# Phase A of a routed-FFN kernel: token transpose and router score merged into one matmul per block, with the PSUM layout and semaphores that go with it

A Trainium2 kernel in raw Bass, reviewed for correctness before it was run.

## The reference

~~~python
import numpy as np
import jax
import jax.numpy as jnp
def _softmax(x, axis=-1):
    return jax.nn.softmax(x, axis=axis)
def _gelu(x):
    return jax.nn.gelu(x, approximate=True)
def _silu(x):
    return jax.nn.silu(x)
def _sigmoid(x):
    return jax.nn.sigmoid(x)
def _layernorm(x, axis=-1, eps=1e-05):
    m = jnp.mean(x, axis=axis, keepdims=True)
    v = jnp.var(x, axis=axis, keepdims=True)
    return (x - m) / jnp.sqrt(v + eps)
def _scatter_add(tgt, idx, src, axis=0):
    return tgt.at[idx].add(src)
def _segment_sum(src, seg, n):
    return jax.ops.segment_sum(src, seg, n)
kernel_name = 'mk_adaln_ffn_d1_seqx_r8_44cdf5'
def setup_inputs(seed: int=0):
    np.random.seed(seed)
    _w = jnp.asarray
    def _rec_inputs():
        import jax
        import jax.numpy as jnp
        _rk = jax.random.key(seed)
        x = -0.000125 + 0.9999 * jax.random.normal(jax.random.fold_in(_rk, 1), (32, 128, 128), jnp.float32)
        _lenS = 128 - jax.random.randint(jax.random.fold_in(_rk, 7), (32,), 0, max(1, 128 // 4) + 1, jnp.int32)
        _lenS2 = 128 - jax.random.randint(jax.random.fold_in(_rk, 8), (32,), 0, max(1, 128 // 4) + 1, jnp.int32)
        itok_B_0_15 = jax.random.randint(jax.random.fold_in(_rk, 11), (32,), 0, 16, jnp.int32)
        return (x, itok_B_0_15)
    x, itok_B_0_15 = _rec_inputs()
    def _L0_cond_setup():
        import jax, jax.numpy as jnp
        import numpy as np
        B, N, DIM = (32, 128, 128)
        HID = 512
        PART = 32
        OUT = 128
        SHARED = OUT - PART
        E = 16
        key = jax.random.key(seed)
        ks = jax.random.split(key, 8)
        s = 0.02
        return {'x': jax.random.normal(ks[0], (B, N, DIM), dtype=jnp.float32), 'indices': jax.random.randint(ks[1], (B,), 0, E, dtype=jnp.int64), 'fc1_w': jax.random.normal(ks[2], (HID, DIM), dtype=jnp.float32) * s, 'fc1_b': jnp.zeros((HID,), dtype=jnp.float32), 'fc2_w': jax.random.normal(ks[3], (SHARED, HID), dtype=jnp.float32) * s, 'fc2_b': jnp.zeros((SHARED,), dtype=jnp.float32), 'experts_w': jax.random.normal(ks[4], (E, PART, HID), dtype=jnp.float32) * s, 'experts_b': jnp.zeros((E, PART), dtype=jnp.float32)}
    _L0_cond_all = _L0_cond_setup()
    _L0_cond_in = {k: v for k, v in _L0_cond_all.items() if k in ('fc1_w', 'fc1_b', 'fc2_w', 'fc2_b', 'experts_w', 'experts_b')}
    del _L0_cond_all
    def _L0_ffn_setup():
        import jax, jax.numpy as jnp
        import numpy as np
        HIDDEN = 128
        NUM_EXPERTS = 8
        TOP_K = 2
        FFN = 512
        BATCH, SEQ = (4, 256)
        key = jax.random.key(seed)
        k_x, k_r, k_w1, k_w2 = jax.random.split(key, 4)
        x = jax.random.normal(k_x, (BATCH, SEQ, HIDDEN), dtype=jnp.float32)
        router_w = jax.random.normal(k_r, (NUM_EXPERTS, HIDDEN), dtype=jnp.float32) * (1.0 / np.sqrt(HIDDEN))
        lim = float(np.sqrt(6.0 / (FFN + HIDDEN)))
        expert_w1 = jax.random.uniform(k_w1, (NUM_EXPERTS, FFN, HIDDEN), dtype=jnp.float32, minval=-lim, maxval=lim)
        expert_w2 = jax.random.uniform(k_w2, (NUM_EXPERTS, HIDDEN, FFN), dtype=jnp.float32, minval=-lim, maxval=lim)
        return {'x': x, 'router_w': router_w, 'expert_w1': expert_w1, 'expert_w2': expert_w2}
    _L0_ffn_all = _L0_ffn_setup()
    _L0_ffn_in = {k: v for k, v in _L0_ffn_all.items() if k in ('router_w', 'expert_w1', 'expert_w2')}
    del _L0_ffn_all
    return {'x': x, 'itok_B_0_15': itok_B_0_15, 'L0_cond_fc1_w': _L0_cond_in['fc1_w'], 'L0_cond_fc1_b': _L0_cond_in['fc1_b'], 'L0_cond_fc2_w': _L0_cond_in['fc2_w'], 'L0_cond_fc2_b': _L0_cond_in['fc2_b'], 'L0_cond_experts_w': _L0_cond_in['experts_w'], 'L0_cond_experts_b': _L0_cond_in['experts_b'], 'L0_ffn_router_w': _L0_ffn_in['router_w'], 'L0_ffn_expert_w1': _L0_ffn_in['expert_w1'], 'L0_ffn_expert_w2': _L0_ffn_in['expert_w2']}
def reference(x, itok_B_0_15, L0_cond_fc1_w, L0_cond_fc1_b, L0_cond_fc2_w, L0_cond_fc2_b, L0_cond_experts_w, L0_cond_experts_b, L0_ffn_router_w, L0_ffn_expert_w1, L0_ffn_expert_w2):
    import jax
    import jax.numpy as jnp
    def _L0_cond_ref(x, indices, fc1_w, fc1_b, fc2_w, fc2_b, experts_w, experts_b):
        import jax, jax.numpy as jnp
        import numpy as np
        B, N, DIM = (32, 128, 128)
        HID = 512
        PART = 32
        OUT = 128
        SHARED = OUT - PART
        E = 16
        h = jax.nn.gelu(jnp.einsum('bnd,hd->bnh', x, fc1_w) + fc1_b, approximate=False)
        shared = jnp.einsum('bnh,sh->bns', h, fc2_w) + fc2_b
        We = experts_w[indices]
        be = experts_b[indices]
        expert_x = jnp.einsum('bnh,bph->bnp', h, We) + be[:, None, :]
        return jnp.concatenate([shared, expert_x], axis=-1)
    def _L0_ffn_ref(x, router_w, expert_w1, expert_w2):
        import jax, jax.numpy as jnp
        import numpy as np
        HIDDEN = 128
        NUM_EXPERTS = 8
        TOP_K = 2
        FFN = 512
        BATCH, SEQ = (4, 256)
        B, S, D = x.shape
        xf = x.reshape(-1, D)
        scores = xf @ router_w.T
        top_v, top_i = jax.lax.top_k(scores, TOP_K)
        routing_w = jax.nn.softmax(top_v, axis=-1)
        out = jnp.zeros_like(xf)
        for e in range(NUM_EXPERTS):
            w_e = jnp.sum(jnp.where(top_i == e, routing_w, 0.0), axis=-1)
            h = jax.nn.gelu(xf @ expert_w1[e].T, approximate=False)
            out = out + h @ expert_w2[e].T * w_e[:, None]
        return out.reshape(B, S, D)
    x = x + _L0_ffn_ref(_L0_cond_ref(x, itok_B_0_15, L0_cond_fc1_w, L0_cond_fc1_b, L0_cond_fc2_w, L0_cond_fc2_b, L0_cond_experts_w, L0_cond_experts_b), L0_ffn_router_w, L0_ffn_expert_w1, L0_ffn_expert_w2)
    return x
_drawn_inputs = setup_inputs
def setup_inputs(seed=0):
    import zlib
    import numpy as np
    out = dict(_drawn_inputs(seed))
    spreads = {'L0_cond_fc1_b': (0.0, 0.363),
     'L0_cond_fc2_b': (0.0, 0.297),
     'L0_cond_experts_b': (0.0, 0.307)}
    factors = {'L0_cond_experts_w': 3.286}
    for name, (base, spread) in spreads.items():
        noise = np.random.default_rng([zlib.crc32(name.encode()), seed]).standard_normal(out[name].shape)
        drawn = base * np.exp(spread * noise) if base else spread * noise
        out[name] = jnp.asarray(drawn.astype(out[name].dtype))
    for name, factor in factors.items():
        out[name] = (out[name] * factor).astype(out[name].dtype)
    return out
~~~

## The kernel before

This version passed the check below.

Parts that the change does not touch are left out, as marked.

~~~python
from contextlib import ExitStack
import concourse.bass as bass
from concourse import mybir
F32 = mybir.dt.float32
F32R = mybir.dt.float32r
BF16 = mybir.dt.bfloat16
I32 = mybir.dt.int32
ALU = mybir.AluOpType
ACT = mybir.ActivationFunctionType
AX = mybir.AxisListType.X
P = 128
SEQS = 32
TOKENS = SEQS * P
HID = 512
FB = HID // P
GB = FB // 2
PART = 32
SHARED = P - PART
CEXP = 16
EXP = 8
TOPK = 2
TILE = 512
RPT = TILE // P
CHUNKS = TOKENS // TILE
UNIT = TILE // 2
ROOM = TOKENS // UNIT + 1
MAXU = TOKENS // UNIT
FILL_UNIT = EXP * ROOM
LEAD = 8
NARROW = 8
WIDE = LEAD + NARROW
TILES = WIDE + NARROW
assert (TOPK * TOKENS + EXP * (UNIT - 1)) // UNIT <= 2 * WIDE + NARROW and NARROW >= EXP
ROW = P + 4
NO_ROW = 1 << 24
POOL_EXP = EXP // 2
LAG = 2
FIN_GROUP = 4
GROUPS = SEQS // FIN_GROUP
MISC_RANK, MISC_TOTAL = 64, 96
class Step:
    def __init__(self, pair, offset, lead=False):
        self.pair, self.offset, self.lead = pair, offset, lead
        self.value = 2 * pair + offset
        self.parity = offset % 2
        self.half = pair + offset // 2
    def __add__(self, d):
        return Step(self.pair, self.offset + d, self.lead)
    def __sub__(self, d):
# ... lines 50 to 78 left out
def run_tiles(eng, body):
    for s in range(LAG):
        body(Step(0, s))
    with eng.Fori(1, LEAD // 2 - 1) as i:
        body(Step(i, 0, lead=True))
        body(Step(i, 1, lead=True))
    for s in range(LEAD - 2, LEAD + LAG):
        body(Step(s // 2, s % 2))
# ... lines 87 to 99 left out
def build(nc, xT, x, itok, fc1T, fc1_b, fc2T, fc2_b, cexpT, cexp_b, routerT, w1T, w2T, out):
    assert LAG == 2
    slots = nc.dram_tensor("slots", ((FILL_UNIT + 2) * UNIT, ROW), F32, kind="Internal").ap()
    results = nc.dram_tensor("results", (TOPK * TOKENS, P), F32, kind="Internal").ap()
# ... lines 104 to 106 left out
    with ExitStack() as ctx:
        def sb(name, shape, dt=F32):
            return ctx.enter_context(nc.sbuf_tensor(name, shape, dt))
        def ps(name, shape):
            return ctx.enter_context(nc.psum_tensor(name, shape, F32))
        def sem(name):
            return ctx.enter_context(nc.semaphore(name))
# ... lines 114 to 116 left out
        fc2 = sb("fc2", [P, 2, FB, SHARED], F32R)
        cexp_raw = sb("cexp_raw", [P, 2, RPT, FB, PART])
        cexp = sb("cexp", [P, 2, 2, FB, RPT, PART], F32R)
        ffn_raw = sb("ffn_raw", [P, 2 * HID])
        ffn = sb("ffn", [P, EXP, 2, 2, HID], F32R)
        z_rows = ffn[:, :, :, :, :].rearrange("p e w h n -> p (e w h n)").bitcast(F32)[:, 0:GROUPS * TOPK * TILE]\
            .rearrange("p (g k n) -> p g k n", g=GROUPS, k=TOPK)
        w1 = sb("w1", [P, 2, 2, HID], F32R)
        w2 = sb("w2", [P, 2, 2, HID], F32R)
        router = sb("router", [P, EXP])
        fc1_bias = sb("fc1_bias", [P, FB])
        fc2_bias = sb("fc2_bias", [SHARED, 1])
        cexp_bias = sb("cexp_bias", [CEXP, PART])
        seq_bias = sb("seq_bias", [P, SEQS])
        x_raw = sb("x_raw", [P, 2, TILE])
        xs = sb("xs", [P, 2, 2, TILE], F32R)
        hid = sb("hid", [P, 2, GB * TILE])
        hs = sb("hs", [P, 2, 2, 2, GB * TILE], F32R)
        yT = sb("yT", [P, TILE])
        y_rows = sb("y_rows", [P, 2, TOPK, RPT, ROW])
        rows = sb("rows", [P, 2, RPT, P])
        picked = sb("picked", [P, 2, RPT, ROW])
        filler = sb("filler", [P, RPT, ROW])
        x_rows = sb("x_rows", [P, SEQS, P])
        pool_raw = x_rows[:, :, :].rearrange("p s d -> p (s d)").rearrange("p (e w n) -> p e w n", e=POOL_EXP, w=2)
        ident = sb("ident", [P, P])
        ones_b = sb("ones_b", [P, P], BF16)
        before = sb("before", [P, P], BF16)
        part_i = sb("part_i", [CEXP, 1], I32)
        part_f = sb("part_f", [CEXP, 1])
        exp_i = sb("exp_i", [P, EXP], I32)
        exp_f = sb("exp_f", [P, EXP])
        room_i = sb("room_i", [P, EXP], I32)
        room = sb("room", [P, EXP])
        fill_i = sb("fill_i", [P, MAXU], I32)
        fill = sb("fill", [P, MAXU])
        tile_i = sb("tile_i", [P, TILES], I32)
        tile_f = sb("tile_f", [P, TILES])
# ... lines 155 to 164 left out
        seq_hot = sb("seq_hot", [CEXP, SEQS])
        top = sb("top", [P, RPT, EXP])
        top_exp = sb("top_exp", [P, RPT, EXP], mybir.dt.uint32)
        chosen = sb("chosen", [P, RPT, TOPK, EXP], BF16)
        either = sb("either", [P, RPT, EXP], BF16)
# ... lines 170 to 200 left out
        where_i = sb("where_i", [P, TILES], I32)
        end_i = sb("end_i", [P, EXP], I32)
        back = sb("back", [P, TILES, RPT], I32)
        back_now = sb("back_now", [P, 2, RPT], I32)
        hp = ps("hp", [P, 2, GB * TILE])
        dn = ps("dn", [P, TILE])
        dx = ps("dx", [P, TILE])
        tr = ps("tr", [P, RPT, P])
        misc = ps("misc", [P, TILE])
        s_const = sem("s_const")
        s_constf = sem("s_constf")
        s_load = [sem(f"s_load{n}") for n in range(9)]
        s_xrows = sem("s_xrows")
        s_xin = [sem(f"s_xin{n}") for n in range(2)]
        s_cexp = [sem(f"s_cexp{n}") for n in range(2)]
        s_pool_w = [sem(f"s_pool_w{n}") for n in range(2)]
        s_pool_hi, s_pool_lo = sem("s_pool_hi"), sem("s_pool_lo")
        s_ffn, s_ffn_hi, s_ffn_lo = sem("s_ffn"), sem("s_ffn_hi"), sem("s_ffn_lo")
        s_fc_hi, s_fc_lo = sem("s_fc_hi"), sem("s_fc_lo")
# ... lines 220 to 240 left out
        class Counts:
            def __init__(self, tag, per_group, width):
# ... lines 243 to 248 left out
                self.hi = sem(tag + "hi")
                self.lo = sem(tag + "lo")
                self.down = sem(tag + "down")
                self.flat = sem(tag + "flat")
                self.flat2 = sem(tag + "flat2")
                self.turned = sem(tag + "turned")
                self.rows = sem(tag + "rows")
                self.rows2 = sem(tag + "rows2")
                self.tin = sem(tag + "tin")
                self.score = sem(tag + "score")
        A = Counts("a_", GB, lambda st: TILE)
        C = Counts("c_", 1, lambda st: st.blocks() * P)
        def by_block(k, st, group):
            width = k.width(st)
            if width == TILE:
                return group
            return group.rearrange("p (n t) -> p n t", t=TILE)[:, :, 0:width]
        def pe_up(pe, k, st, g, weight):
            wait(pe, k.gelu, 2 * k.per * (st.value - 1) + k.per * (g + 1))
            width = k.width(st)
            for n in range(GB):
# ... lines 270 to 272 left out
                for m, (w, v) in enumerate(passes):
                    mm = pe.matmul(dst, weight[:, w, cols], xs[:, st.parity, v, 0:width],
                                   start=m == 0, stop=m == len(passes) - 1)
                if k.per == GB or n == GB - 1:
                    mm.then_inc(k.up, 1)
        def pe_down(pe, k, st, g, products, last_inc, between=None):
            wait(pe, k.lo, 2 * st.value + g + 1)
            width = k.width(st)
            for dst, weight in products:
                for n in range(GB):
                    f = g * GB + n
                    for m, (w, v) in enumerate([(0, 1), (1, 0), (0, 0)]):
                        mm = pe.matmul(dst, weight(w, f), hs[:, st.parity, v, g, n * TILE:n * TILE + width],
                                       start=(f == 0 and m == 0), stop=(f == FB - 1 and m == 2))
                if between and dst is products[0][0]:
                    between()
            if last_inc:
                mm.then_inc(k.down, 1)
        def act_gelu(act, k, st, g, bias):
            wait(act, k.lo, 2 * (st.value - 1) + g + 1)
            n_per = GB // k.per
            for n in range(k.per):
                wait(act, k.up, 2 * k.per * st.value + k.per * g + n + 1)
                cols = slice(n * n_per * TILE, (n + 1) * n_per * TILE)
                if bias is None:
                    ins = act.activation(by_block(k, st, hid[:, g, :]), by_block(k, st, hp[:, g, :]), ACT.Gelu)
                else:
                    f = g * GB + n
                    ins = act.activation(hid[:, g, cols], hp[:, g, cols], ACT.Gelu, bias=bias[:, f:f + 1])
                ins.then_inc(k.gelu, 1)
        def act_high(act, k, st, g):
            wait(act, k.gelu, 2 * k.per * st.value + k.per * (g + 1))
            wait(act, k.down, st.value - 1)
            act.activation(by_block(k, st, hs[:, st.parity, 0, g, :]), by_block(k, st, hid[:, g, :]), ACT.Copy)\
               .then_inc(k.hi, 1)
        def act_hidden(act, k, st, g, bias):
# ... lines 309 to 317 left out
        def load_picked(eng, st, row):
            eng.dma_start(picked[:, st.parity, 0:st.blocks(), :].rearrange("p r w -> p (r w)"),
                         slots[bass.ds(row, st.blocks() * P), :].rearrange("(p r) w -> p (r w)", p=P))\
              .then_inc(s_pick[st.parity], 16)
# ... lines 322 to 331 left out
        def _(sp):
            sp.dma_start(x_raw[:, 0, :], xT[:, 0:TILE]).then_inc(s_xin[0], 16)
            sp.dma_start(fc1_raw[:, :], fc1T).then_inc(s_load[1], 16)
            sp.dma_start(fc1_bias[:, :], fc1_b).then_inc(s_load[2], 16)
            sp.dma_start(fc2_raw[:, :, :], fc2T).then_inc(s_load[3], 16)
            sp.dma_start(x_raw[:, 1, :], xT[:, TILE:2 * TILE]).then_inc(s_xin[1], 16)
            sp.dma_start(itok_row[:, :], itok).then_inc(s_load[0], 16)
            sp.dma_start(itok_all[:, :], itok.to_broadcast((CEXP, SEQS))).then_inc(s_load[5], 16)
            sp.dma_start(cexp_bias[:, :], cexp_b).then_inc(s_load[6], 16)
            sp.dma_start(fc2_bias[:, :], fc2_b).then_inc(s_load[4], 16)
            sp.dma_start(router[:, :], routerT).then_inc(s_load[7], 16)
            def load_x(st):
                c, u = st.value, st.parity
                wait(sp, A.xlo, c - 1)
                sp.dma_start(x_raw[:, u, :], xT[:, bass.ds(c * TILE, TILE)]).then_inc(s_xin[u], 16)
            def load_cexp(st):
                c, u = st.value, st.parity
                wait(sp, s_clo, c - 1)
                sp.wait_ge(s_load[0], 16)
                sp.sem_inc(s_sp_go, 1)
                for r in range(RPT):
# ... lines 353 to 414 left out
                sp.wait_ge(s_fin, g + 1)
                sp.dma_start(out_store[:, g * FIN_GROUP:(g + 1) * FIN_GROUP, :],
                             z_rows[:, g, 0, :].rearrange("p (s d) -> p s d", d=P)).then_inc(s_out, 16)
            sp.wait_ge(s_out, 16 * GROUPS)
        @block_ctx.gpsimd
        def _(pool):
            pool.sem_inc(s_yfree, 2)
            pool.sem_inc(s_zfree, 2)
            pool.memset(ones_f[:, :], 1.0).then_inc(s_const, 1)
            pool.memset(ident[:, :], 1.0).then_inc(s_const, 1)
            pool.memset(before[:, :], 1.0).then_inc(s_const, 1)
            pool.memset(ones_b[:, :], 1.0).then_inc(s_const, 1)
            pool.memset(filler[:, :, :], 0.0).then_inc(s_filler, 1)
            pool.memset(y_rows[:, :, :, :, P:ROW], 0.0).then_inc(s_const, 1)
            pool.iota(part_i[:, :], [[0, 1]], base=0, channel_multiplier=1).then_inc(s_const, 1)
            pool.iota(exp_i[:, :], [[1, EXP]], base=0, channel_multiplier=0).then_inc(s_const, 1)
            pool.iota(room_i[:, :], [[ROOM * UNIT, EXP]], base=0, channel_multiplier=0).then_inc(s_const, 1)
            pool.iota(fill_i[:, :], [[UNIT, MAXU]], base=0, channel_multiplier=0).then_inc(s_const, 1)
            for n, entries in enumerate((slice(0, WIDE), slice(WIDE, TILES))):
                size = entries.stop - entries.start
                pool.iota(tile_i[:, entries], [[1, size]], base=0, channel_multiplier=0).then_inc(s_const, 1)
                pool.iota(units_i[:, entries], [[2 - n, size]], base=0, channel_multiplier=0).then_inc(s_const, 1)
            pool.iota(carry_i[:, :, :], [[0, EXP], [1, RPT + 1]], base=0, channel_multiplier=0)\
                .then_inc(s_const, 1)
            pool.iota(result_row[:, :, :, :], [[RPT, CHUNKS], [TOKENS, TOPK], [1, RPT]], base=0,
                      channel_multiplier=SEQS).then_inc(s_const, 1)
            pool.wait_ge(s_const, 15)
            pool.affine_select(out=ident[:, :], in_=ident[:, :], compare_op=ALU.is_equal, fill=0.0,
                               base=0, pattern=[[-1, P]], channel_multiplier=1).then_inc(s_const, 1)
            pool.affine_select(out=before[:, :], in_=before[:, :], compare_op=ALU.is_gt, fill=0.0,
                               base=0, pattern=[[1, P]], channel_multiplier=-1).then_inc(s_const, 1)
            pool.wait_ge(s_filler, 1)
            pool.memset(filler[:, :, P:P + 1].bitcast(I32), NO_ROW).then_inc(s_filler, 1)
            with pool.Fori(0, POOL_EXP) as e:
                hi = ffn[:, bass.ds(e, 1), :, 0, :].rearrange("p e w n -> p (e w) n")
                lo = ffn[:, bass.ds(e, 1), :, 1, :].rearrange("p e w n -> p (e w) n")
                raw = pool_raw[:, bass.ds(e, 1), :, :].rearrange("p e w n -> p (e w) n")
# ... lines 452 to 457 left out
            def spread(st):
                c, u = st.value, st.parity
                wait(pool, A.rows, c + 1)
                wait(pool, A.rows2, c + 1)
                wait(pool, s_slot, c + 1)
                pool.sem_inc(s_go, 1)
                for r in range(RPT):
# ... lines 465 to 467 left out
                    for k in range(TOPK):
                        n = r * TOPK + k
                        pool.indirect_dma_start(
                            out=slots, out_offset=bass.IndirectOffsetOnAxis(ap=slot[:, u, n:n + 1], axis=0),
                            in_=y_rows[:, u, k, r, :], in_offset=None).then_inc(s_spread[u], 16)
            run_pairs(pool, CHUNKS, spread)
            def send_back(st):
                t, u = st.value, st.parity
                wait(pool, C.rows, t + 1)
                blocks = st.blocks()
                pool.tensor_copy(back_now[:, u, 0:blocks], back[:, bass.ds(t, 1), 0:blocks].rearrange("p t r -> p (t r)"))\
# ... lines 479 to 481 left out
                for r in range(st.blocks()):
# ... lines 483 to 485 left out
                    pool.indirect_dma_start(
                        out=results, out_offset=bass.IndirectOffsetOnAxis(ap=back_now[:, u, r:r + 1], axis=0),
                        in_=rows[:, u, r, :], in_offset=None,
                        bounds_check=TOPK * TOKENS - 1, oob_is_err=False).then_inc(s_zout[u], 16)
            send_back(Step(0, 0))
            send_back(Step(0, 1))
            with pool.Fori(1, LEAD // 2) as i:
                send_back(Step(i, 0, lead=True))
                send_back(Step(i, 1, lead=True))
            send_back(Step(LEAD // 2, 0))
            send_back(Step(LEAD // 2, 1))
# ... lines 497 to 507 left out
        def _(act):
            act.wait_ge(s_const, 1)
            act.activation(warm[:, :], ones_f[:, 0:1], ACT.Gelu)
            act.wait_ge(s_load[1], 16)
            act.activation(fc1[:, 0, :], fc1_raw[:, :], ACT.Copy).then_inc(s_fc_hi, 1)
            def split_x(st):
                wait(act, s_xin[st.parity], 16 * st.half + 16)
                act.activation(xs[:, st.parity, 0, :], x_raw[:, st.parity, :], ACT.Copy).then_inc(A.xhi, 1)
            split_x(Step(0, 0))
            act.wait_ge(s_load[3], 16)
            act.activation(fc2[:, 0, :, :], fc2_raw[:, :, :], ACT.Copy).then_inc(s_fc_hi, 1)
            act.wait_ge(s_load[2], 16)
            def staged_high(h):
                wait(act, s_pool_w[h], 32)
                for e in range(h * POOL_EXP // 2, (h + 1) * POOL_EXP // 2):
                    act.activation(ffn[:, e, :, 0, :], pool_raw[:, e, :, :], ACT.Copy).then_inc(s_pool_hi, 1)
            def step_a(st):
                if st.is_step(0):
                    split_x(st + 1)
                if st.within(CHUNKS):
                    act_gelu(act, A, st, 0, fc1_bias)
                if (st - 2).within(CHUNKS):
                    done = st - 2
                    wait(act, A.turned, done.value + 1)
                    wait(act, A.rows, done.value + 1)
                    act.activation(y_rows[:, done.parity, 1, :, 0:P], tr[:, :, :], ACT.Copy)\
                       .then_inc(A.rows2, 1)
                if st.within(CHUNKS):
                    if (st + 1).within(CHUNKS) and not st.is_step(0):
                        split_x(st + 1)
                    if st.is_step(0):
                        act_high(act, A, st, 0)
                    wait(act, s_cexp[st.parity], 16 * RPT * (st.half + 1))
                    act.activation(cexp[:, st.parity, 0, :, :, :],
                                   cexp_raw[:, st.parity, :, :, :].rearrange("p r f c -> p f r c"),
                                   ACT.Copy).then_inc(s_chi, 1)
                    if not st.is_step(0):
                        act_high(act, A, st, 0)
                    if st.parity == 1:
                        wait(act, s_ffn, 32 * (st.half + 1))
                        act.activation(ffn[:, bass.ds(POOL_EXP + st.half, 1), :, 0, :]
                                       .rearrange("p e w n -> p (e w) n"),
                                       ffn_raw[:, :].rearrange("p (w n) -> p w n", w=2), ACT.Copy)\
                           .then_inc(s_ffn_hi, 1)
                    act_hidden(act, A, st, 1, fc1_bias)
                if (st - 1).within(CHUNKS):
                    c = (st - 1).value
                    wait(act, A.down, c + 1)
                    wait(act, A.score, c)
                    act.activation(yT[0:SHARED, :], dn[0:SHARED, :], ACT.Identity, bias=fc2_bias[:, 0:1])\
                       .then_inc(A.flat2, 1)
                    if st.is_step(1):
                        for h in range(2):
                            staged_high(h)
            act.wait_ge(s_load[4], 16)
            run_steps(act, CHUNKS, step_a)
            write_fillers(act, range(EXP // 2, EXP))
            act.wait_ge(s_gap, 1)
            act.activation(egap[:, :], gap[:, :], ACT.Exp).then_inc(s_exp, 1)
            act.activation(warm[:, :], ones_f[:, 0:1], ACT.Gelu)
            def split_picked(st):
                wait(act, C.tin, st.value + 1)
                width = C.width(st)
                act.activation(xs[:, st.parity, 0, 0:width], dx[:, 0:width], ACT.Copy).then_inc(C.xhi, 1)
            def step_c(st):
                if (st + 2).within(TILES):
# ... lines 574 to 585 left out
            def scale_second(g):
                act.wait_ge(s_z[g], 16 * TOPK)
                z1 = z_rows[:, g, 1, :].rearrange("p (s d) -> p s d", d=P)
                for r in range(FIN_GROUP):
                    ins = act.activation(z1[:, r, :], z1[:, r, :], ACT.Copy,
                                         scale=gate[:, 1, g * FIN_GROUP + r:g * FIN_GROUP + r + 1])
                ins.then_inc(s_second, 1)
            for g in range(GROUPS):
                scale_second(g)
        @block_ctx.vector
        def _(dve):
            links = [0]
            def link(ins):
                links[0] += 1
                ins.then_inc(s_chain, 1)
                dve.wait_ge(s_chain, links[0])
            dve.wait_ge(s_fc_hi, 1)
# ... lines 603 to 608 left out
            split_x(Step(0, 0))
            dve.wait_ge(s_const, 17)
            dve.tensor_copy(part_f[:, :], part_i[:, :])
            dve.tensor_copy(exp_f[:, :], exp_i[:, :])
            dve.tensor_copy(room[:, :], room_i[:, :])
            dve.tensor_copy(run[:, :, 0], room_i[:, :])
            dve.tensor_copy(fill[:, :], fill_i[:, :])
            dve.tensor_copy(tile_f[:, :], tile_i[:, :])
            dve.tensor_copy(units_f[:, :], units_i[:, :])
            dve.tensor_scalar(wide_run[:, :], carry_i[:, :, :].rearrange("p e r -> p (e r)")[:, 0:EXP + 1], 0.0,
                              None, ALU.mult)
            dve.tensor_scalar(carry[:, :, :], carry_i[:, :, :], 1.0, None, ALU.min)
            dve.wait_ge(s_load[5], 16)
            link(dve.tensor_copy(itok_f[:, :], itok_all[:, :]))
            dve.tensor_scalar(seq_hot[:, :], itok_f[:, :], part_f[:, 0:1], None, ALU.is_equal)\
               .then_inc(s_hot, 1)
            dve.wait_ge(s_fc_hi, 2)
            dve.tensor_tensor(fc2[:, 1, :, :], fc2_raw[:, :, :], fc2[:, 0, :, :].bitcast(F32), ALU.subtract)\
               .then_inc(s_fc_lo, 1)
            LINKS = 8
            def linker(c):
                n = [0]
                def link_c(ins):
                    n[0] += 1
                    ins.then_inc(s_route, 1)
                    wait(dve, s_route, LINKS * c + n[0])
                return link_c, n
            def choose(st, link_c):
                dve.sem_inc(s_dve_go, 1)
                for r in range(RPT):
                    ins = dve.max(top[:, r, :], misc[:, r * EXP:(r + 1) * EXP])
                link_c(ins)
                dve.sem_inc(s_dve_go, 1)
                for r in range(RPT):
                    ins = dve.max_index(top_exp[:, r, :], top[:, r, :], misc[:, r * EXP:(r + 1) * EXP])
                link_c(ins)
                seqs = bass.ds(st.value * RPT, RPT)
                dve.tensor_tensor(gap[:, seqs], top[:, :, 1], top[:, :, 0], ALU.subtract)
                link_c(dve.tensor_tensor(
                    chosen[:, :, :, :], exp_f[:, :].unsqueeze(1).unsqueeze(1).to_broadcast((P, RPT, TOPK, EXP)),
                    top_exp[:, :, 0:TOPK].unsqueeze(3).to_broadcast((P, RPT, TOPK, EXP)), ALU.is_equal))
                dve.tensor_tensor(either[:, :, :], chosen[:, :, 0, :], chosen[:, :, 1, :], ALU.add)\
                   .then_inc(s_either, 1)
            def place_pairs(st, link_c):
                wait(dve, s_ranked, st.value + 1)
                link_c(dve.tensor_copy(run[:, :, 1:RPT + 1],
                                       misc[:, MISC_TOTAL:MISC_TOTAL + RPT * EXP]
                                       .rearrange("p (r e) -> p e r", e=EXP)))
                link_c(dve.tensor_tensor_scan(base[:, :, :].rearrange("p e r -> p (e r)"),
# ... lines 658 to 661 left out
                link_c(dve.tensor_tensor(place[:, :, :], base[:, :, 0:RPT].rearrange("p e r -> p r e"),
                                         misc[:, MISC_RANK:MISC_RANK + RPT * EXP]
                                         .rearrange("p (r e) -> p r e", e=EXP), ALU.add))
                link_c(dve.tensor_tensor(place_c[:, :, :, :],
# ... lines 666 to 670 left out
            def step_a(st):
                done = st - 2
                link_c, n = linker(done.value)
                if done.within(CHUNKS):
                    wait(dve, A.turned, done.value + 1)
                    wait(dve, s_yfree, done.value + 1)
                    dve.tensor_copy(y_rows[:, done.parity, :, :, P:P + 1].bitcast(I32)
                                    .rearrange("p k r w -> p (k r w)"),
                                    result_row[:, bass.ds(done.value, 1), :, :].rearrange("p c k r -> p (c k r)"))
                    dve.tensor_copy(y_rows[:, done.parity, 0, :, 0:P], tr[:, :, :]).then_inc(A.rows, 1)
                    wait(dve, A.score, done.value + 1)
                    choose(done, link_c)
                if st.within(CHUNKS):
                    if (st + 1).within(CHUNKS):
                        split_x(st + 1)
                    if st.is_step(0):
                        dve_hidden(dve, A, st, 0)
                    wait(dve, s_chi, st.value + 1)
                    dve.tensor_tensor(cexp[:, st.parity, 1, :, :, :],
                                      cexp_raw[:, st.parity, :, :, :].rearrange("p r f c -> p f r c"),
                                      cexp[:, st.parity, 0, :, :, :].bitcast(F32), ALU.subtract)\
                       .then_inc(s_clo, 1)
                if done.within(CHUNKS):
                    place_pairs(done, link_c)
                    assert n[0] == LINKS
                if st.within(CHUNKS):
# ... lines 697 to 703 left out
                                          ffn[:, e, :, 0, :].rearrange("p e w n -> p (e w) n").bitcast(F32),
                                          ALU.subtract).then_inc(s_ffn_lo, 1)
                if st.is_step(1):
                    dve.wait_ge(s_bias, 1)
                    dve.tensor_copy(seq_bias[SHARED:P, :], misc[SHARED:P, 0:SEQS]).then_inc(s_biasc, 1)
                    dve.wait_ge(s_biasc, 1)
                if (st - 1).within(CHUNKS):
                    c = (st - 1).value
                    wait(dve, A.down, c + 1)
                    wait(dve, A.score, c)
                    for r in range(RPT):
                        ins = dve.tensor_scalar(yT[SHARED:P, r * P:(r + 1) * P],
                                                dx[r * PART:(r + 1) * PART, r * P:(r + 1) * P],
                                                seq_bias[SHARED:P, bass.ds(c * RPT + r, 1)], None, ALU.add)
                    ins.then_inc(A.flat, 1)
                if st.within(CHUNKS):
                    dve_hidden(dve, A, st, 1)
            run_steps(dve, CHUNKS, step_a)
            dve.sem_inc(s_gap, 1)
# ... lines 723 to 725 left out
            link(dve.tensor_tensor(over[:, :, :], count[:, :].unsqueeze(2).to_broadcast((P, EXP, MAXU)),
                                   fill[:, :].unsqueeze(1).to_broadcast((P, EXP, MAXU)), ALU.is_gt))
            dve.tensor_reduce(units[:, :], over[:, :, :], AX, ALU.add)
            link(dve.tensor_reduce(pairs_of[:, :],
# ... lines 730 to 732 left out
            link(dve.scalar_tensor_tensor(wide_max[:, :], pairs_left[:, :], float(WIDE), pairs_of[:, :],
                                          ALU.add, ALU.min))
            link(dve.tensor_scalar(wide_run[:, 0:EXP], wide_max[:, :], 0.0, None, ALU.max))
            link(dve.scalar_tensor_tensor(odd[:, :], wide_run[:, 0:EXP], -2.0, units[:, :], ALU.mult, ALU.add))
            link(dve.tensor_tensor_scan(odd_upto[:, :], ones_f[:, :], odd[:, :], 0.0, ALU.mult, ALU.add))
# ... lines 738 to 769 left out
            def step_c(st):
                if (st - 2).within(TILES):
                    done = st - 2
                    wait(dve, C.turned, done.value + 1)
                    wait(dve, s_zfree, done.value + 1)
                    blocks = done.blocks()
                    dve.tensor_copy(rows[:, done.parity, 0:blocks, :], tr[:, 0:blocks, :]).then_inc(C.rows, 1)
                if st.within(TILES):
                    if (st + 1).within(TILES):
                        split_picked(st + 1)
                    dve_hidden(dve, C, st, 0)
                if (st - 1).within(TILES):
                    wait(dve, C.down, st.value)
                    wait(dve, C.turned, st.value - 1)
                    width = C.width(st - 1)
                    dve.tensor_copy(yT[:, 0:width], dn[:, 0:width]).then_inc(C.flat, 1)
                if st.within(TILES):
                    dve_hidden(dve, C, st, 1)
# ... lines 788 to 790 left out
            def finish(g):
                dve.wait_ge(s_z[g], 16 * TOPK)
                z0 = z_rows[:, g, 0, :].rearrange("p (s d) -> p s d", d=P)
                for r in range(FIN_GROUP):
                    s = g * FIN_GROUP + r
                    ins = dve.scalar_tensor_tensor(z0[:, r, :], z0[:, r, :], gate[:, 0, s:s + 1], x_rows[:, s, :],
                                                   ALU.mult, ALU.add)
                ins.then_inc(s_half, 1)
            for g in range(GROUPS):
                finish(g)
        @block_ctx.tensor
        def _(pe):
            def step_a(st):
                if st.is_step(1):
                    setup()
                if st.within(CHUNKS):
                    wait(pe, A.xlo, st.value + 1)
                    pe_up(pe, A, st, 0, fc1)
                if (st - 2).within(CHUNKS):
                    c = (st - 2).value
                    wait(pe, A.flat, c + 1)
                    wait(pe, A.flat2, c + 1)
                    wait(pe, A.rows2, c)
                    for r in range(RPT):
                        mm = pe.transpose(tr[:, r, :], yT[:, r * P:(r + 1) * P], ident[:, :])
                    mm.then_inc(A.turned, 1)
                    for r in range(RPT):
                        mm = pe.matmul(misc[:, r * EXP:(r + 1) * EXP], yT[:, r * P:(r + 1) * P],
                                       router[:, :], start=True, stop=True)
                    mm.then_inc(A.score, 1)
                prev = st - 1
                def down(g, last, between=None):
                    if prev.within(CHUNKS):
                        u = prev.parity
                        pe_down(pe, A, prev, g,
                                [(dn[0:SHARED, :], lambda w, f: fc2[:, w, f, :]),
                                 (dx[:, :], lambda w, f: cexp[:, u, w, f, :, :].rearrange("p r c -> p (r c)"))],
                                last, between)
                if prev.within(CHUNKS):
# ... lines 830 to 832 left out
                def rank():
                    wait(pe, s_either, st.value - 1)
                    pairs = either[:, :, :].rearrange("p r e -> p (r e)")
                    pe.matmul(misc[:, MISC_RANK:MISC_RANK + RPT * EXP], before[:, :], pairs,
                              start=True, stop=True)
                    pe.matmul(misc[:, MISC_TOTAL:MISC_TOTAL + RPT * EXP], ones_b[:, :], pairs,
                              start=True, stop=True).then_inc(s_ranked, 1)
                if st.within(CHUNKS):
                    down(0, False)
                    if (st - 2).within(CHUNKS):
                        rank()
                    pe_up(pe, A, st, 1, fc1)
                    down(1, True)
                else:
                    down(0, False, between=rank)
                    if not prev.within(CHUNKS):
                        rank()
                    down(1, True)
            def setup():
                pe.wait_ge(s_load[6], 16)
                pe.wait_ge(s_hot, 1)
                pe.matmul(misc[SHARED:P, 0:SEQS], cexp_bias[:, :], seq_hot[:, :], start=True, stop=True)\
                  .then_inc(s_bias, 1)
                pe.wait_ge(s_load[7], 16)
                pe.wait_ge(s_const, 17)
                pe.wait_ge(s_fc_lo, 2)
            pe.wait_ge(s_fc_lo, 1)
            run_steps(pe, CHUNKS, step_a)
            def transpose_picked(st):
                u = st.parity
                wait(pe, s_pick[u], 16 * (st.half + 1))
                wait(pe, C.xlo, st.value)
                for r in range(st.blocks()):
                    mm = pe.transpose(dx[:, r * P:(r + 1) * P], picked[:, u, r, 0:P], ident[:, :])
                mm.then_inc(C.tin, 1)
            def step_c(st):
                if st.within(TILES):
                    wait(pe, C.xlo, st.value + 1)
                    wait(pe, s_w1[st.parity], 16 * (st.half + 1))
                    pe_up(pe, C, st, 0, w1[:, st.parity, :, :])
                if (st + 1).within(TILES):
                    transpose_picked(st + 1)
                if (st - 2).within(TILES):
                    c = (st - 2).value
                    wait(pe, C.flat, c + 1)
                    for r in range((st - 2).blocks()):
                        mm = pe.transpose(tr[:, r, :], yT[:, r * P:(r + 1) * P], ident[:, :])
                    mm.then_inc(C.turned, 1)
                prev = st - 1
                def down(g, last):
                    if prev.within(TILES):
                        u = prev.parity
                        pe_down(pe, C, prev, g, [(dn[:, 0:C.width(prev)], lambda w, f: w2[:, u, w, f * P:(f + 1) * P])], last)
                if prev.within(TILES):
                    wait(pe, s_w2[prev.parity], 16 * (prev.half + 1))
                    wait(pe, C.flat, st.value - 1)
                down(0, False)
                if st.within(TILES):
                    pe_up(pe, C, st, 1, w1[:, st.parity, :, :])
                down(1, True)
            transpose_picked(Step(0, 0))
            run_tiles(pe, step_c)
def kernel(x, itok_B_0_15, L0_cond_fc1_w, L0_cond_fc1_b, L0_cond_fc2_w, L0_cond_fc2_b,
# ... lines 896 to 900 left out
    arrays = {
# ... lines 902 to 910 left out
        "cexp_b": np.asarray(L0_cond_experts_b),
        "routerT": np.asarray(L0_ffn_router_w).T,
        "w1T": np.asarray(L0_ffn_expert_w1).transpose(2, 0, 1),
        "w2T": np.asarray(L0_ffn_expert_w2).reshape(EXP, P, FB, P).transpose(3, 0, 2, 1).reshape(P, EXP, HID),
# ... lines 915 to 917 left out
    args = [nc.dram_tensor(k, v.shape, mybir.dt.from_np(v.dtype), kind="ExternalInput").ap()
            for k, v in arrays.items()]
    out = nc.dram_tensor("out", (SEQS, P, P), F32, kind="ExternalOutput").ap()
# ... lines 921 to 924 left out
~~~

## The change

The change puts the identity and the router weights side by side in one SBUF tensor `turn`. One fp32 matmul per 128-token block then yields both the transposed rows and the eight router scores, in place of a transpose plus a separate small matmul. Each result is 136 columns wide, so three blocks go in the `tr` bank and the fourth in a free part of `misc`. The separate `score` semaphore is dropped, because `turned` now covers both results.

~~~diff
--- before.py
+++ after.py
@@ -36,9 +36,9 @@
 POOL_EXP = EXP // 2
 LAG = 2
 FIN_GROUP = 4
 GROUPS = SEQS // FIN_GROUP
-MISC_RANK, MISC_TOTAL = 64, 96
+MISC_RANK, MISC_TOTAL, MISC_BLOCK = 64, 96, 128
 class Step:
     def __init__(self, pair, offset, lead=False):
         self.pair, self.offset, self.lead = pair, offset, lead
         self.value = 2 * pair + offset
@@ -122,9 +122,10 @@
         z_rows = ffn[:, :, :, :, :].rearrange("p e w h n -> p (e w h n)").bitcast(F32)[:, 0:GROUPS * TOPK * TILE]\
             .rearrange("p (g k n) -> p g k n", g=GROUPS, k=TOPK)
         w1 = sb("w1", [P, 2, 2, HID], F32R)
         w2 = sb("w2", [P, 2, 2, HID], F32R)
-        router = sb("router", [P, EXP])
+        turn = sb("turn", [P, P + EXP])
+        ident, router = turn[:, 0:P], turn[:, P:P + EXP]
         fc1_bias = sb("fc1_bias", [P, FB])
         fc2_bias = sb("fc2_bias", [SHARED, 1])
         cexp_bias = sb("cexp_bias", [CEXP, PART])
         seq_bias = sb("seq_bias", [P, SEQS])
@@ -138,9 +139,8 @@
         picked = sb("picked", [P, 2, RPT, ROW])
         filler = sb("filler", [P, RPT, ROW])
         x_rows = sb("x_rows", [P, SEQS, P])
         pool_raw = x_rows[:, :, :].rearrange("p s d -> p (s d)").rearrange("p (e w n) -> p e w n", e=POOL_EXP, w=2)
-        ident = sb("ident", [P, P])
         ones_b = sb("ones_b", [P, P], BF16)
         before = sb("before", [P, P], BF16)
         part_i = sb("part_i", [CEXP, 1], I32)
         part_f = sb("part_f", [CEXP, 1])
@@ -206,8 +206,12 @@
         dn = ps("dn", [P, TILE])
         dx = ps("dx", [P, TILE])
         tr = ps("tr", [P, RPT, P])
         misc = ps("misc", [P, TILE])
+        three = tr[:, :, :].rearrange("p r d -> p (r d)")[:, 0:(RPT - 1) * (P + EXP)]\
+            .rearrange("p (r n) -> p r n", n=P + EXP)
+        fourth = misc[:, MISC_BLOCK:MISC_BLOCK + P + EXP]
+        scored = [three[:, r, :] for r in range(RPT - 1)] + [fourth]
         s_const = sem("s_const")
         s_constf = sem("s_constf")
         s_load = [sem(f"s_load{n}") for n in range(9)]
         s_xrows = sem("s_xrows")
@@ -254,9 +258,8 @@
                 self.turned = sem(tag + "turned")
                 self.rows = sem(tag + "rows")
                 self.rows2 = sem(tag + "rows2")
                 self.tin = sem(tag + "tin")
-                self.score = sem(tag + "score")
         A = Counts("a_", GB, lambda st: TILE)
         C = Counts("c_", 1, lambda st: st.blocks() * P)
         def by_block(k, st, group):
             width = k.width(st)
@@ -338,9 +341,9 @@
             sp.dma_start(itok_row[:, :], itok).then_inc(s_load[0], 16)
             sp.dma_start(itok_all[:, :], itok.to_broadcast((CEXP, SEQS))).then_inc(s_load[5], 16)
             sp.dma_start(cexp_bias[:, :], cexp_b).then_inc(s_load[6], 16)
             sp.dma_start(fc2_bias[:, :], fc2_b).then_inc(s_load[4], 16)
-            sp.dma_start(router[:, :], routerT).then_inc(s_load[7], 16)
+            sp.dma_start(router, routerT).then_inc(s_load[7], 16)
             def load_x(st):
                 c, u = st.value, st.parity
                 wait(sp, A.xlo, c - 1)
                 sp.dma_start(x_raw[:, u, :], xT[:, bass.ds(c * TILE, TILE)]).then_inc(s_xin[u], 16)
@@ -420,9 +423,9 @@
         def _(pool):
             pool.sem_inc(s_yfree, 2)
             pool.sem_inc(s_zfree, 2)
             pool.memset(ones_f[:, :], 1.0).then_inc(s_const, 1)
-            pool.memset(ident[:, :], 1.0).then_inc(s_const, 1)
+            pool.memset(ident, 1.0).then_inc(s_const, 1)
             pool.memset(before[:, :], 1.0).then_inc(s_const, 1)
             pool.memset(ones_b[:, :], 1.0).then_inc(s_const, 1)
             pool.memset(filler[:, :, :], 0.0).then_inc(s_filler, 1)
             pool.memset(y_rows[:, :, :, :, P:ROW], 0.0).then_inc(s_const, 1)
@@ -438,9 +441,9 @@
                 .then_inc(s_const, 1)
             pool.iota(result_row[:, :, :, :], [[RPT, CHUNKS], [TOKENS, TOPK], [1, RPT]], base=0,
                       channel_multiplier=SEQS).then_inc(s_const, 1)
             pool.wait_ge(s_const, 15)
-            pool.affine_select(out=ident[:, :], in_=ident[:, :], compare_op=ALU.is_equal, fill=0.0,
+            pool.affine_select(out=ident, in_=ident, compare_op=ALU.is_equal, fill=0.0,
                                base=0, pattern=[[-1, P]], channel_multiplier=1).then_inc(s_const, 1)
             pool.affine_select(out=before[:, :], in_=before[:, :], compare_op=ALU.is_gt, fill=0.0,
                                base=0, pattern=[[1, P]], channel_multiplier=-1).then_inc(s_const, 1)
             pool.wait_ge(s_filler, 1)
@@ -529,9 +532,10 @@
                 if (st - 2).within(CHUNKS):
                     done = st - 2
                     wait(act, A.turned, done.value + 1)
                     wait(act, A.rows, done.value + 1)
-                    act.activation(y_rows[:, done.parity, 1, :, 0:P], tr[:, :, :], ACT.Copy)\
+                    act.activation(y_rows[:, done.parity, 1, 0:RPT - 1, 0:P], three[:, :, 0:P], ACT.Copy)
+                    act.activation(y_rows[:, done.parity, 1, RPT - 1, 0:P], fourth[:, 0:P], ACT.Copy)\
                        .then_inc(A.rows2, 1)
                 if st.within(CHUNKS):
                     if (st + 1).within(CHUNKS) and not st.is_step(0):
                         split_x(st + 1)
@@ -552,9 +556,9 @@
                     act_hidden(act, A, st, 1, fc1_bias)
                 if (st - 1).within(CHUNKS):
                     c = (st - 1).value
                     wait(act, A.down, c + 1)
-                    wait(act, A.score, c)
+                    wait(act, A.turned, c)
                     act.activation(yT[0:SHARED, :], dn[0:SHARED, :], ACT.Identity, bias=fc2_bias[:, 0:1])\
                        .then_inc(A.flat2, 1)
                     if st.is_step(1):
                         for h in range(2):
@@ -635,13 +639,13 @@
                 return link_c, n
             def choose(st, link_c):
                 dve.sem_inc(s_dve_go, 1)
                 for r in range(RPT):
-                    ins = dve.max(top[:, r, :], misc[:, r * EXP:(r + 1) * EXP])
+                    ins = dve.max(top[:, r, :], scored[r][:, P:P + EXP])
                 link_c(ins)
                 dve.sem_inc(s_dve_go, 1)
                 for r in range(RPT):
-                    ins = dve.max_index(top_exp[:, r, :], top[:, r, :], misc[:, r * EXP:(r + 1) * EXP])
+                    ins = dve.max_index(top_exp[:, r, :], top[:, r, :], scored[r][:, P:P + EXP])
                 link_c(ins)
                 seqs = bass.ds(st.value * RPT, RPT)
                 dve.tensor_tensor(gap[:, seqs], top[:, :, 1], top[:, :, 0], ALU.subtract)
                 link_c(dve.tensor_tensor(
@@ -676,10 +680,10 @@
                     wait(dve, s_yfree, done.value + 1)
                     dve.tensor_copy(y_rows[:, done.parity, :, :, P:P + 1].bitcast(I32)
                                     .rearrange("p k r w -> p (k r w)"),
                                     result_row[:, bass.ds(done.value, 1), :, :].rearrange("p c k r -> p (c k r)"))
-                    dve.tensor_copy(y_rows[:, done.parity, 0, :, 0:P], tr[:, :, :]).then_inc(A.rows, 1)
-                    wait(dve, A.score, done.value + 1)
+                    dve.tensor_copy(y_rows[:, done.parity, 0, 0:RPT - 1, 0:P], three[:, :, 0:P])
+                    dve.tensor_copy(y_rows[:, done.parity, 0, RPT - 1, 0:P], fourth[:, 0:P]).then_inc(A.rows, 1)
                     choose(done, link_c)
                 if st.within(CHUNKS):
                     if (st + 1).within(CHUNKS):
                         split_x(st + 1)
@@ -709,9 +713,9 @@
                     dve.wait_ge(s_biasc, 1)
                 if (st - 1).within(CHUNKS):
                     c = (st - 1).value
                     wait(dve, A.down, c + 1)
-                    wait(dve, A.score, c)
+                    wait(dve, A.turned, c)
                     for r in range(RPT):
                         ins = dve.tensor_scalar(yT[SHARED:P, r * P:(r + 1) * P],
                                                 dx[r * PART:(r + 1) * PART, r * P:(r + 1) * P],
                                                 seq_bias[SHARED:P, bass.ds(c * RPT + r, 1)], None, ALU.add)
@@ -811,14 +815,10 @@
                     wait(pe, A.flat, c + 1)
                     wait(pe, A.flat2, c + 1)
                     wait(pe, A.rows2, c)
                     for r in range(RPT):
-                        mm = pe.transpose(tr[:, r, :], yT[:, r * P:(r + 1) * P], ident[:, :])
+                        mm = pe.matmul(scored[r], yT[:, r * P:(r + 1) * P], turn[:, :], start=True, stop=True)
                     mm.then_inc(A.turned, 1)
-                    for r in range(RPT):
-                        mm = pe.matmul(misc[:, r * EXP:(r + 1) * EXP], yT[:, r * P:(r + 1) * P],
-                                       router[:, :], start=True, stop=True)
-                    mm.then_inc(A.score, 1)
                 prev = st - 1
                 def down(g, last, between=None):
                     if prev.within(CHUNKS):
                         u = prev.parity
@@ -862,9 +862,9 @@
                 u = st.parity
                 wait(pe, s_pick[u], 16 * (st.half + 1))
                 wait(pe, C.xlo, st.value)
                 for r in range(st.blocks()):
-                    mm = pe.transpose(dx[:, r * P:(r + 1) * P], picked[:, u, r, 0:P], ident[:, :])
+                    mm = pe.transpose(dx[:, r * P:(r + 1) * P], picked[:, u, r, 0:P], ident)
                 mm.then_inc(C.tin, 1)
             def step_c(st):
                 if st.within(TILES):
                     wait(pe, C.xlo, st.value + 1)
@@ -875,9 +875,9 @@
                 if (st - 2).within(TILES):
                     c = (st - 2).value
                     wait(pe, C.flat, c + 1)
                     for r in range((st - 2).blocks()):
-                        mm = pe.transpose(tr[:, r, :], yT[:, r * P:(r + 1) * P], ident[:, :])
+                        mm = pe.transpose(tr[:, r, :], yT[:, r * P:(r + 1) * P], ident)
                     mm.then_inc(C.turned, 1)
                 prev = st - 1
                 def down(g, last):
                     if prev.within(TILES):
~~~

## The check

The check is the build for the chip, then a run in the instruction-level simulator with its race detector on. The run must end, and the outputs must be finite and agree with the reference within bounds. The ways it can end:

A. it passes
B. a data race: two accesses to the same memory (SBUF, PSUM or DRAM) that nothing orders, a PSUM bank conflict among them
C. a semaphore race: a wait that different increments can meet, or an increment or clear that is not ordered with a wait and can change what the wait sees
D. deadlock or hang: instructions wait on each other for ever, whether the build finds the cycle, the simulator stops, or the run times out
E. NaN or inf turns up in an output or on the way
F. wrong values: finite, but they differ from the reference by more than the check allows
G. a read of memory that was never written or still holds another tile's data, or an access out of bounds
H. the build refuses the kernel: no space, an operand or instruction that the hardware rules do not allow, or a check of the builder such as low-precision accumulation
I. the chip stops the program with an error

## The review, before the run

**Shapes and layout: safe.** `three` covers 3 × 136 = 408 of `tr`'s 512 columns. `fourth` is `misc[:, 128:264]`, clear of rank (64..95) and total (96..127). Each matmul output stays inside one bank. The sliced copies match: [P,3,128] and [P,128].

**Operands: safe.** `turn[:, 0:P]` comes from Pool and the last eight columns from the router DMA, which are disjoint bytes. `setup()` waits `s_load[7]` and `s_const` 17 at step 1, and the first fused matmul is at step 2.

**Accumulation bits: safe.** Every matmul into `tr` and `misc` is a single start/stop group. A later `start=True` clears bits and not data, so nothing is lost.

**yT reuse: safe.** `wait(act, A.turned, c)` and `wait(dve, A.turned, c)` replace the score wait. `turned` sits on the last matmul that reads `yT`.

**Counts: safe.** `choose` still makes three links, so `LINKS = 8` holds. `A.rows` and `A.rows2` still rise once per chunk, each on the second of two in-order copies.

**Next chunk's PE write: safe.** It waits `A.rows2` c, and `A.flat` c+1, which follows `choose(c-1)` and `place_pairs(c-1)` in DVE order. `seq_bias` has left `misc` before `A.flat` 1.

**Numerics: safe.** An identity matmul in fp32 reproduces the rows, and the scores are the same product as before.

**PSUM banks, two engines at once: not closed.** The Trainium skill's PSUM page says that any two of TensorE, ScalarE and VectorE on one bank and quadrant at once collide. It includes read against read and disjoint columns.

In the old code each bank had one user at a time. DVE read `tr` and raised `A.rows`, and only then did ACT read `tr`. `choose` read only `misc`, which ACT never touched.

1. *`tr`, DVE against ACT.* DVE raises `A.rows` on the `fourth` copy and goes straight into `choose`. There `dve.max(top[:, r, :], scored[r][:, P:P + EXP])` reads `tr` for r = 0..2, and `max_index` reads it again. ACT is released by that same `A.rows` and starts its Copy of `three[:, :, 0:P]`, also in `tr`. Nothing orders the two.
 - By the skill's VectorE cycle table the ACT copy takes about (172+384)/1.2 ≈ 460 ns. Each `max` takes about 130 ns.
 - The accesses therefore overlap in real time on chunk 0, and on every later chunk.

2. *`misc`, DVE against ACT.* ACT's copy of `fourth[:, 0:P]` has no order against `max` and `max_index` on `scored[3]`.

3. *`misc`, PE against ACT.* `rank()` writes columns 64..127 after only `wait(pe, s_either, st.value - 1)`. `s_either` comes from DVE's `choose`, which never waits for `A.rows2`.
 - PE's own `A.rows2` wait in that step is for count c, which is the previous chunk. ACT's read for chunk c raises the count to c+1.
 - The shown `A.lo` wait in `pe_down` concerns chunk c+1's hidden block, which ACT handled a step earlier. It does not cover this read.
 - A PE write and an ACT read of one bank are therefore unordered. This holds even if the detector ignores read pairs.

ACT could wait until `choose` has finished with both banks, and `rank` could wait for `A.rows2` c+1. Neither wait is in the diff.

**Deadlock: unlikely.** A wait was removed and no new cycle appears.

**Least trust:** the stretch after `A.rows` is raised. There `choose` and ACT's two copies share `tr` and `misc`, and `rank` follows without waiting for ACT.

The doubt that remains is whether the detector treats disjoint columns of one bank as a conflict. No bytes overlap between a write and an unordered read.

Chances: A 21%, B 68%, C 2%, D 2%, E 1%, F 2%, G 1%, H 2%, I 1%.

Forecast: B

## The result

The version failed with a data race.

~~~text
PsumBankConflict: PSUM bank conflict (core 0): Activation READ(tr) and the earlier DVE READ(tr) both use PSUM bank 6, partitions 0-31, and nothing orders them: the earlier instruction is DVE instruction #34 and engine Activation is only synchronized with DVE instructions through #31. Two engines may not access one 2048-byte PSUM bank within the same 32-partition quadrant at the same time, reads included and whether or not their bytes overlap (here partitions 0-127 on DVE and 0-127 on Activation): the bank is one single-ported RAM per partition and the hardware does not arbitrate. On trn2 the NEFF runs to completion and NRT reports TRAINIUM_NC_ERROR_TYPE_PSUM_COLLISION (NRT_EXEC_COMPLETED_WITH_ERR, code 1004), a colliding read can return corrupted data and a colliding Activation or DVE write is mostly dropped; measured for every pairing of a PE write, an Activation read or write and a DVE read or write in one block, clean across quadrants and across banks. Order the two with a semaphore wait, or put them on different banks. (neuron-cc's scheduler fences such pairs, in a pass concourse does not run; Tile serializes the accesses to each PSUM bank.)
Prior Instruction I-2426 : DVE Max out=[dt.float32@top_set+16:[[32, 128], [1, 8]]] in=[dt.float32@tr_set+400:[[512, 128], [1, 8]]] 
Current Instruction I-1677 : ACT Activation wait:S[a_rows]>=R[Activation_tmp_1658] out=[dt.float32@y_rows_set+528:[[2112, 128], [132, 3], [1, 128]]] in=[dt.float32@tr_set:[[512, 128], [136, 3], [1, 128]], 0, 1, 0] func=ActivationFunctionType.Copy 
~~~

## The repair

A later version passed the same check. Against the failing version:

~~~diff
--- before.py
+++ after.py
@@ -527,20 +527,19 @@
             def step_a(st):
                 if st.is_step(0):
                     split_x(st + 1)
                 if st.within(CHUNKS):
                     act_gelu(act, A, st, 0, fc1_bias)
                 if (st - 2).within(CHUNKS):
                     done = st - 2
                     wait(act, A.turned, done.value + 1)
                     wait(act, A.rows, done.value + 1)
-                    act.activation(y_rows[:, done.parity, 1, 0:RPT - 1, 0:P], three[:, :, 0:P], ACT.Copy)
-                    act.activation(y_rows[:, done.parity, 1, RPT - 1, 0:P], fourth[:, 0:P], ACT.Copy)\
+                    act.activation(y_rows[:, done.parity, 1, :, 0:P], y_rows[:, done.parity, 0, :, 0:P], ACT.Copy)\
                        .then_inc(A.rows2, 1)
                 if st.within(CHUNKS):
                     if (st + 1).within(CHUNKS) and not st.is_step(0):
                         split_x(st + 1)
                     if st.is_step(0):
                         act_high(act, A, st, 0)
                     wait(act, s_cexp[st.parity], 16 * RPT * (st.half + 1))
                     act.activation(cexp[:, st.parity, 0, :, :, :],
                                    cexp_raw[:, st.parity, :, :, :].rearrange("p r f c -> p f r c"),
~~~

## Why

The failing pair is two reads of `tr`. One is ACT's `act.activation(y_rows[:, done.parity, 1, 0:RPT - 1, 0:P], three[:, :, 0:P], ACT.Copy)`. The other is DVE's `dve.max(top[:, r, :], scored[r][:, P:P + EXP])`.

Before the change, the only PSUM bank that `choose` read was that of `misc`, which ACT's `y_rows` copy did not touch. In `tr`, DVE copied the rows and raised `A.rows`, and only then did ACT copy them again. That semaphore was enough, because the `tr` copy was DVE's last use of the bank for the chunk.

The change moved the scores of three blocks into `tr` and the fourth block's rows into `misc`. DVE now raises `A.rows` on the copy of `fourth[:, 0:P]`. It then enters `choose` and reads `tr` again, through `max` and `max_index` with r = 0..2. ACT waits for `A.rows`, which covers the copies but not what DVE does after them.

The message's numbers agree.
- The DVE input offset 400 is 2 × 136 + 128, and the output offset 16 is 2 × 8. This is the `max` with r = 2.
- ACT is synchronized through DVE instruction #31, and the conflict is #34. If #31 is the `fourth` copy that raises `A.rows`, and the `sem_inc` is not counted, the three `max` instructions are #32, #33 and #34.
- ACT's input has three blocks at a step of 136, which is `three[:, :, 0:P]`.
- ACT's output offset 528 is 4 × 132, so k = 1 and parity 0. The chunk is even.
- Bank 6 is `tr`: `hp` takes four banks, and `dn` and `dx` one each.

No bytes are shared: one side reads columns 0..127 of each block, the other columns 128..135. The tool rejects the pair because the bank and quadrant are the same and nothing orders the two reads.

The repair replaces both ACT copies with one: `act.activation(y_rows[:, done.parity, 1, :, 0:P], y_rows[:, done.parity, 0, :, 0:P], ACT.Copy)`. ACT now takes the rows from SBUF, where DVE has just put them, and no longer reads `tr` or `misc` at this place. `wait(act, A.rows, done.value + 1)` becomes the true data dependency and is placed correctly for it. The values are unchanged, since both ends are fp32 copies.

This cures the fault. ACT's copy no longer uses the two banks, so this copy needs no ordering against `choose`. The later version passed. The same line also removes ACT from `misc`, and so closes the review's two other pairs: ACT against `choose` on `scored[3]`, and ACT against PE's `rank()`. The run stopped at the first conflict and shows neither of these pairs.

The repair's hunk holds no unrelated change. The merged matmul, the `turn` tensor, the 136-column layout and the loss of `A.score` stay as they were, and that version passes. `wait(act, A.turned, done.value + 1)` remains, although ACT no longer reads PSUM there.

The message does not name the chunk. If its numbers count the DVE instructions run since the start, and the steps run in order, #34 is too low for chunk 2 or later, which leaves chunk 0. How it counts is not stated, `run_steps` is left out and the wait value is a register, so this is not settled. The run does not show whether the `misc` pairs would have been reported. An alternative would keep ACT in PSUM, make it wait until `choose` is finished, and make `rank` wait for ACT. It is not run.

## On a chip

Yes, if the two accesses meet in time: the Trainium skill's PSUM page reports that a ScalarE read with a VectorE read on one bank and quadrant raised `PSUM_COLLISION` on every measured execute, even at disjoint columns, with mostly wrong data for the readers. Here that could spoil the second copy of the token rows or the router scores. This version was not run on a chip. The code shows that nothing prevents the overlap, not that it happens.

## The review in hindsight

The review was right, and its first pair is the one reported. The deciding step was to ask what DVE does after the instruction that carries the semaphore: "DVE raises `A.rows` on the `fourth` copy and goes straight into `choose`." From there it noted that `scored[r]` for r = 0..2 lies in `tr`, the bank that ACT is released to read. It also applied the rule to reads against reads and to disjoint columns, which the message confirms.

Comparing with the old layout, in which "`choose` read only `misc`, which ACT never touched", explained why the same semaphore had been enough before.

One statement goes beyond its support: "The accesses therefore overlap in real time on chunk 0, and on every later chunk." The order of the instructions shows only that nothing forbids the overlap. The cycle estimates give durations and not the moment at which ACT reaches its copy, so they make an overlap plausible and no more. The run names one unordered pair with an even chunk. The finding did not need the claim.

Its proposed cure, further waits on ACT and in `rank`, differs from the repair. Moving ACT's source to SBUF removes the `misc` pairs as well.

## What to carry to other kernels

When results are repacked among PSUM banks, list again which engines touch each bank and quadrant, reads and disjoint columns included. For each handover, check that the semaphore comes after the first engine's last access to the bank, and not merely after the copy it was named for. If a second engine needs data that the first has already copied to SBUF, reading that copy takes this read out of the bank. Check then that the second engine waits for the copy to complete, as `A.rows` already ensured here, and that nothing overwrites the copy before it has been read.
